# A change to a kernel

A Trainium2 kernel in Tile for eight cores. Each change is traced through the code before it is run; then its result is given, and at the end why.

## The inputs

From the reference program:

~~~python
kernel_name = 'mk_early_fusion_d1_tok_img768_r4_5a510f'
~~~

The reference program's inputs, by name, type and shape, before any split over the cores:

~~~text
x: bfloat16 [32, 3, 96, 96]
txt: bfloat16 [32, 77, 192]
L0_tok_offset_w: bfloat16 [512, 3, 16, 16]
L0_tok_offset_b: bfloat16 [512]
L0_tok_dconv_w: bfloat16 [192, 3, 16, 16]
L0_tok_bn_gamma: bfloat16 [192]
L0_tok_bn_beta: bfloat16 [192]
L0_attn_W_qkv: bfloat16 [192, 576]
L0_attn_b_qkv: bfloat16 [576]
L0_ffn_slots: bfloat16 [64, 192]
L0_ffn_scale: bfloat16 [64]
L0_ffn_fc1_weight: bfloat16 [64, 192, 768]
L0_ffn_fc1_bias: bfloat16 [64, 768]
L0_ffn_fc2_weight: bfloat16 [64, 768, 192]
L0_ffn_fc2_bias: bfloat16 [64, 192]
L0_ffn_norm_weight: bfloat16 [192]
~~~

## The kernel

This version passes the check below.

~~~python
import numpy as np
import ml_dtypes
import concourse.bass as bass
from concourse import mybir
from concourse.libnrt import PhysicalAddress
from concourse.replica_groups import get_dma_mask_from_physical, logical_to_physical_core_id
BF = mybir.dt.bfloat16
F32 = mybir.dt.float32
I32 = mybir.dt.int32
ACT = mybir.ActivationFunctionType
ALU = mybir.AluOpType
AX = mybir.AxisListType
ENG = mybir.EngineType
GROUPS = [list(range(8))]
CORES = ("core_a", "core_b", "hbm")
NB = 4
R = 2
XP = 100
TXT = 77
WP = 96
IMG = 36
T = IMG + TXT
D = 192
D1 = D + 1
EPS = 1e-5
LOGEXP = "natural_log_exp_and_others"
GELU = "gelu_and_others"
def input_shard_spec():
    return {
        "x": (CORES, None, None, None),
        "txt": (CORES, None, None),
        "L0_ffn_fc1_weight": (CORES, None, None),
        "L0_ffn_fc1_bias": (CORES, None),
        "L0_ffn_fc2_weight": (CORES, None, None),
        "L0_ffn_fc2_bias": (CORES, None),
    }
C_ID, C_SEL, C_NSEL, C_MASK, C_PERM = 0, 128, 224, 320, 320 + T
C_END = C_PERM + T + 1
def _constants():
    real = np.array([(i % 6) * 6 + i // 6 for i in range(IMG)] + list(range(IMG, T)))
    t, s = real[:, None], real[None, :]
    mask = np.where(s >= t, np.float32(0.99) ** np.maximum(s - t, 0).astype(np.float32), 0.0) / np.sqrt(np.float32(D))
    c = np.zeros((128, C_END), dtype=np.float32)
    c[:, :128] = np.eye(128)
    c[:T, C_MASK:C_MASK + T] = mask
    for b in range(NB):
        for ho in range(6):
            for q in range(4):
                c[b * 24 + ho * 4 + q, C_SEL + q * 24 + ho * 4 + b] = 1.0
    c[:, C_NSEL:C_NSEL + 96] = -c[:, C_SEL:C_SEL + 96]
    c[np.arange(T), C_PERM + real] = 1.0
    return c.astype(ml_dtypes.bfloat16)
def kernel(tc, ins, outs):
    nc = tc.nc
    V, S, P, G = nc.vector, nc.scalar, nc.tensor, nc.gpsimd
    out = outs[0]
    x, txt = ins["x"], ins["txt"]
    consts_d = nc.inline_tensor(_constants(), name="consts")
    with tc.tile_pool(name="sb", bufs=1) as sb, \
            tc.tile_pool(name="wk", bufs=4) as wk, \
            tc.tile_pool(name="ps", bufs=1, space=bass.MemoryType.PSUM) as ps, \
            tc.tile_pool(name="hbm", bufs=1, space=bass.MemoryType.DRAM) as hbm, \
            tc.manual_schedule(engines={ENG.Activation, ENG.DVE, ENG.PE, ENG.SP, ENG.Pool}):
        def bank(n=512, dt=F32, parts=128, name="t"):
            return ps.tile([parts, n], dt, name=name, tag="t", bufs=3)
        def one(tag, n=512, parts=128):
            return ps.tile([parts, n], F32, name=tag, tag=tag)
        st = sb.tile([WP, 3, 768], BF, name="st")
        V.memset(st[:, :, 0:192], 0.0)
        V.memset(st[:, 2:3, 576:768], 0.0)
        G.memset(st[:, 0:2, 576:768], 0.0)
        zt = sb.tile([128, 512], BF, name="zt")
        V.memset(zt[:], 0.0)
        cst = sb.tile([128, C_END], BF, name="cst")
        ow = sb.tile([128, 4, 768], BF, name="ow")
        owd = [ins["L0_tok_offset_w"][i * 256:(i + 1) * 256].rearrange("(q o) c h w -> o q (c h w)", q=2) for i in range(2)]
        nc.sync.dma_start(out=ow[:, 0:2, :], in_=owd[0])
        nc.scalar.dma_start(out=cst[:, 0:C_NSEL], in_=consts_d[:, 0:C_NSEL])
        ident = cst[:, 0:128]
        mask = cst[:T, C_MASK:C_MASK + T]
        sel = cst[:WP, C_SEL:C_SEL + 96]
        nsel = cst[:WP, C_NSEL:C_NSEL + 96]
        perm = cst[:T, C_PERM:C_PERM + T + 1]
        for b in range(NB):
            eng = (nc.sync, nc.scalar)[b % 2]
            p0 = b * 24
            xb = x[b].rearrange("c h w -> c (h w)")
            src = bass.AP(tensor=xb.tensor, offset=xb[0:1, 2 * 96:2 * 96 + 1].offset, ap=[[384, 22], [9216, 3], [1, 768]])
            eng.dma_start(out=st[p0 + 1:p0 + 23], in_=src)
        xe = x.rearrange("b c h w -> b c (h w)")
        G.dma_start(out=st[0:WP:24, :, 192:768], in_=xe[:, :, 0:576])
        G.dma_start(out=st[23:WP:24, :, 0:576], in_=xe[:, :, 90 * 96:96 * 96])
        nc.sync.dma_start(out=ow[:, 2:4, :], in_=owd[1])
        S.preload_act_table_set(LOGEXP)
        owT = sb.tile([97, 8, 512], BF, name="owT")
        nc.sync.dma_start(out=cst[:, C_NSEL:], in_=consts_d[:, C_NSEL:])
        nc.sync.dma_start(out=owT[96:97, 0, :], in_=ins["L0_tok_offset_b"].rearrange("(a n) -> a n", a=1))
        ofz = sb.tile([128, 4, 6, WP], BF, name="ofz")
        G.memset(ofz[:], 0.0)
        txs = sb.tile([TXT, NB, D], BF, name="txs")
        nc.sync.dma_start(out=txs[:], in_=txt.rearrange("b t d -> t b d"))
        dw = sb.tile([96, 2, 768], BF, name="dw")
        nc.sync.dma_start(out=dw[:], in_=ins["L0_tok_dconv_w"].rearrange("(h o) c y x -> o h (c y x)", h=2))
        wq = sb.tile([97, 2, 577], BF, name="wq")
        G.memset(wq[96:97, 1, :], 0.0)
        nc.sync.dma_start(out=wq[:96, :, 0:576], in_=ins["L0_attn_W_qkv"].rearrange("(h p) n -> p h n", h=2))
        nc.sync.dma_start(out=wq[96:97, 0, 0:576], in_=ins["L0_attn_b_qkv"].rearrange("(a n) -> a n", a=1))
        htok = sb.tile([T, NB, D1], BF, name="htok")
        gb = sb.tile([96, 2, 2], BF, name="gb")
        nc.sync.dma_start(out=gb[:, 0, :], in_=ins["L0_tok_bn_gamma"].rearrange("(h p) -> p h", h=2))
        nc.sync.dma_start(out=gb[:, 1, :], in_=ins["L0_tok_bn_beta"].rearrange("(h p) -> p h", h=2))
        nw = sb.tile([T, D], BF, name="nw")
        nc.sync.dma_start(out=nw[:], in_=ins["L0_ffn_norm_weight"].rearrange("(a n) -> a n", a=1).to_broadcast([T, D]))
        b2 = sb.tile([8, D], BF, name="b2")
        nc.sync.dma_start(out=b2[:], in_=ins["L0_ffn_fc2_bias"][:, :])
        w1 = sb.tile([97, 8, 2, 768], BF, name="w1")
        w2 = sb.tile([128, 8, 6, D], BF, name="w2")
        nc.sync.dma_start(out=w1[96:97, :, 0, :], in_=ins["L0_ffn_fc1_bias"].rearrange("(a s) n -> a s n", a=1))
        for s in range(8):
            nc.sync.dma_start(out=w1[:96, s], in_=ins["L0_ffn_fc1_weight"][s].rearrange("(h p) o -> p h o", h=2))
        for s in range(8):
            nc.sync.dma_start(out=w2[:, s], in_=ins["L0_ffn_fc2_weight"][s].rearrange("(j p) o -> p j o", j=6))
        epsv = sb.tile([128, 10], F32, name="epsv")
        eps_at = {}
        def const(val):
            if val not in eps_at:
                eps_at[val] = len(eps_at)
                V.memset(epsv[:, eps_at[val]:eps_at[val] + 1], val)
            return eps_at[val]
        SQ = float(np.sqrt(192.0))
        for val in (0.0, -1.0, EPS, EPS * EPS / (1 + EPS), D * EPS, float(np.log(SQ)), 1e-30, float(np.log(1e5))):
            const(val)
        def rsqrt(dst, src, eps, np_, gain=1.0):
            i, g = const(eps), const(0.0 if gain == 1.0 else float(np.log(gain)))
            S.activation(dst, src, ACT.Ln, bias=epsv[:np_, i:i + 1])
            S.activation(dst, dst, ACT.Exp, scale=-0.5, bias=epsv[:np_, g:g + 1])
        def keep_warm(n, cols=512, tag="sacc0"):
            w = one(tag) if tag else bank()
            for _ in range(n):
                P.matmul(w[:, 0:cols], zt[:, 0:128], zt[:, 0:cols], start=True, stop=True, skip_group_check=True)
        ones = sb.tile([T, 128], BF, name="ones")
        V.memset(ones[:], 1.0)
        onef = sb.tile([128, 1], F32, name="onef")
        V.memset(onef[:], 1.0)
        XD = sb.tile([WP, 8, 3, XP], BF, name="XD")
        YD = sb.tile([WP, 7, 3, XP], BF, name="YD")
        XY = sb.tile([WP, 7, 3, XP], BF, name="XY")
        for t_ in (XD, YD):
            f = t_[:].rearrange("p r c w -> p (r c) w")
            V.memset(f[:, :, 0:R], 0.0)
            V.memset(f[:, :, R + 95:XP], 0.0)
        xT = sb.tile([97, 6, 2, 4, 24], BF, name="xT")
        G.memset(xT[96:97, :, 0, 0, :], 1.0)
        slots = sb.tile([64, D], BF, name="slots")
        G.dma_start(out=slots[:], in_=ins["L0_ffn_slots"][:, :])
        sscale = sb.tile([64, 1], BF, name="sscale")
        G.dma_start(out=sscale[:], in_=ins["L0_ffn_scale"].rearrange("(s a) -> s a", a=1))
        dwr = sb.tile([96, 2, 768], BF, name="dwr")
        xh = sb.tile([97, 2, NB, T], BF, name="xh")
        G.memset(xh[96:97, 0], 1.0)
        yr = sb.tile([97, 8, 2, 8, NB], BF, name="yr")
        G.memset(yr[96:97, :, 0], 1.0)
        wT = sb.tile([96, 8, D], BF, name="wT")
        qT = sb.tile([96, 2, NB, T], BF, name="qT")
        kT = sb.tile([96, 2, NB, T], BF, name="kT")
        s1 = sb.tile([TXT, 2, NB], F32, name="s1")
        v1 = sb.tile([TXT, NB], F32, name="v1")
        g1 = sb.tile([TXT, NB], F32, name="g1")
        n1 = sb.tile([TXT, NB], F32, name="n1")
        junk = sb.tile([T, D], BF, name="junk")
        xt1 = sb.tile([TXT, NB, D], BF, name="xt1")
        ssq = sb.tile([64, 1], F32, name="ssq")
        sj = sb.tile([64, D], BF, name="sj")
        sl = sb.tile([64, D], BF, name="sl")
        slT = sb.tile([96, 2, 64], BF, name="slT")
        nm = sb.tile([TXT, NB], F32, name="nm")
        txc = sb.tile([TXT, NB, D1], BF, name="txc", tag="owr")
        wm = sb.tile([97, 2], F32, name="wm")
        b2T = sb.tile([128, 2, 8], BF, name="b2T")
        nws = sb.tile([T, D], BF, name="nws")
        def conv_weights(k4):
            pt = bank(1024, BF)
            for k in range(4):
                for h in range(2):
                    P.transpose(pt[:96, k * 192 + h * 96:k * 192 + h * 96 + 96],
                                dwr[:, h, (k4 * 4 + k) * 96:(k4 * 4 + k + 1) * 96], ident[:96, :96])
            S.copy(wT[:, k4 * 4:k4 * 4 + 4].rearrange("p k o -> p (k o)"), pt[:96, :768])
        def text_stats(b):
            S.activation(junk[:TXT], txs[:, b], ACT.Square, accum_out=s1[:, 1, b:b + 1])
            S.activation(junk[:TXT], txs[:, b], ACT.Copy, accum_out=s1[:, 0, b:b + 1])
        def text_var():
            V.tensor_scalar(nm[:], s1[:, 0], -1.0 / D, None, op0=ALU.mult)
            V.tensor_mul(v1[:], nm[:], nm[:])
            V.scalar_tensor_tensor(v1[:], s1[:, 1], 1.0 / D, v1[:], op0=ALU.mult, op1=ALU.subtract)
            V.tensor_scalar(ssq[:], ssq[:], 1e-10, None, op0=ALU.max)
        def text_rstd():
            rsqrt(g1[:], v1[:], EPS, TXT)
            rsqrt(ssq[:], ssq[:], 0.0, 64)
        def text_bias():
            V.tensor_mul(n1[:], nm[:], g1[:])
            V.tensor_mul(ssq[:], ssq[:], sscale[:])
        def text_norm():
            for b in range(NB):
                S.activation(xt1[:, b], txs[:, b], ACT.Identity, scale=g1[:, b:b + 1], bias=n1[:, b:b + 1])
            S.activation(sl[:], slots[:], ACT.Copy, scale=ssq[:])
            S.mul(nws[:], nw[:], float((1.0 + EPS) ** -0.5))
        def text_centre():
            for b in range(NB):
                S.activation(txc[:, b, 0:D], txs[:, b], ACT.Identity, bias=nm[:, b:b + 1])
            S.mul(txc[:, :, D], nm[:], -1.0)
            nc.sync.dma_start(out=htok[IMG:T], in_=txc[:])
        def centre_v():
            wv = wq[:, :, 384:576]
            V.tensor_reduce(wm[:], wv, axis=AX.X, op=ALU.add)
            V.tensor_scalar(wm[:], wm[:], 1.0 / D, None, op0=ALU.mult)
            V.tensor_sub(wv, wv, wm[:].unsqueeze(2).to_broadcast([97, 2, D]))
            V.tensor_copy(wq[:, :, 576], wm[:])
        def text_transpose():
            pt = bank(1024, BF)
            for h in range(2):
                for b in range(NB):
                    o0 = (h * NB + b) * 78
                    P.transpose(pt[:96, o0:o0 + TXT], xt1[:, b, h * 96:(h + 1) * 96], ident[:TXT, :TXT])
            pu = bank(1024, BF)
            for h in range(2):
                P.transpose(pu[:96, h * 64:h * 64 + 64], sl[:, h * 96:(h + 1) * 96], ident[:64, :64])
            P.transpose(pu[:, 128:136], b2[:, 0:128], ident[:8, :8])
            P.transpose(pu[:, 136:144], b2[:, 64:192], ident[:8, :8])
            return pt, pu
        def text_out(pt, pu):
            S.copy(xh[:96, :, :, IMG:T], pt[:96, 0:8 * 78].rearrange("p (h b t) -> p h b t", h=2, b=NB)[:, :, :, 0:TXT])
            S.copy(slT[:].rearrange("p h s -> p (h s)"), pu[:96, 0:128])
            S.copy(b2T[:].rearrange("p i s -> p (i s)"), pu[:, 128:144])
        def text_qk(which):
            dst = (qT, kT)[which]
            for h in range(2):
                pq = bank(NB * TXT, parts=96)
                for c in range(2):
                    kk = 97 - c
                    o0 = which * D + h * 96
                    P.matmul(pq[:], wq[:kk, c, o0:o0 + 96], xh[:kk, c, :, IMG:T], start=c == 0, stop=c == 1)
                (V.tensor_copy if h else S.copy)(dst[:, h, :, IMG:T], pq[:].rearrange("p (b t) -> p b t", b=NB))
        keep_warm(5, tag=None)
        owr = sb.tile([128, 4, 768], BF, name="owr", tag="owr")
        owp = {}
        def transpose_weights(o):
            V.tensor_copy(owr[:, o].rearrange("o (y c x) -> o y c x", c=3, y=16),
                          ow[:, o].rearrange("o (c y x) -> o y c x", c=3, y=16))
            owp[o] = bank(1024, BF) if o > 1 else ps.tile([128, 1024], BF, name="owp%d" % o, tag="off%d" % o)
            for k in range(8):
                P.transpose(owp[o][:96, k * 128:(k + 1) * 128], owr[:, o, k * 96:(k + 1) * 96], ident)
        def offset_weights(o):
            (V.tensor_copy if o % 2 else S.copy)(owT[:96, :, o * 128:(o + 1) * 128],
                                                 owp[o][:96, :].rearrange("p (k o) -> p k o", k=8))
        for o in range(2):
            transpose_weights(o)
        def spread(t4):
            return t4[:].rearrange("p w h (y c x) -> p (h y) c w x", y=2, c=3)
        def win(t, r0, c0):
            return t[:, r0:r0 + 4, :, c0:c0 + 96].rearrange("p y c (w x) -> p y c w x", w=6)
        sacc = [one("sacc%d" % i) for i in range(3)]
        def accumulate(pr, first, last, m):
            for wo in range(6):
                for kh in range(2):
                    slot = (wo % 2) * 2 + kh
                    P.matmul(sacc[wo // 2][:96, slot * 96:slot * 96 + 96], pr[:, wo, kh, :], m,
                             start=first and slot == 0, stop=last, skip_group_check=True)
        pr0 = sb.tile([WP, 6, 2, 96], BF, name="pr0")
        str_ = st[:].rearrange("p c (r w x) -> p r c w x", r=8, w=6)
        stv = st[:].rearrange("p c (r w) -> p c r w", r=8)
        offset_weights(0)
        G.tensor_sub(YD[:, :, :, R:R + 96].rearrange("p r c w -> p c r w"), stv[:, :, 1:8], stv[:, :, 0:7])
        for k in range(4):
            V.tensor_copy(spread(pr0)[:, k], str_[:, R + k])
        offset_weights(1)
        accumulate(pr0, True, False, sel)
        keep_warm(2, tag=None)
        for i in (1, 0, 2):
            (V.tensor_copy if i == 1 else S.copy)(
                xT[:96, 2 * i:2 * i + 2].rearrange("p a b c d -> p (a b c d)"), sacc[i][:96, 0:384])
        offp = []
        d = sb.tile([WP, 2, 384], BF, name="d")
        def offsets_out(qo, first=True, last=True):
            for wo in range(6):
                P.matmul(offp[wo // 4][:, (wo % 4) * 128:(wo % 4 + 1) * 128], ofz[:, qo, wo, :], ident,
                         start=first and qo == 0 and wo % 4 == 0, stop=last and qo == 3, skip_group_check=True)
        def offsets_in(qo):
            pt = bank(144)
            k = 0
            for q in range(4):
                for kh in range(2):
                    kk = 97 if k == 0 else 96
                    P.matmul(pt[:], owT[:kk, k, qo * 128:(qo + 1) * 128], xT[:kk, :, kh, q, :],
                             start=k == 0, stop=k == 7)
                    k += 1
            return (ofz[:, qo].rearrange("p w (b h q) -> p w h b q", b=4, h=6)[:, :, :, :, qo],
                    pt[:].rearrange("p (w h b) -> p w h b", w=6, h=6))
        taken = offsets_in(0)
        S.copy(*taken)
        transpose_weights(2)
        transpose_weights(3)
        V.tensor_sub(XD[:, :, :, R:R + 95].rearrange("p r c w -> p c r w"), stv[:, :, :, 1:96], stv[:, :, :, 0:95])
        V.tensor_copy(XD[:, :, :, R - 1:R].rearrange("p r c w -> p c r w"), stv[:, :, :, 0:1])
        V.tensor_scalar(XD[:, :, :, R + 95:R + 96].rearrange("p r c w -> p c r w"), stv[:, :, :, 95:96], -1.0, None, op0=ALU.mult)
        offset_weights(2)
        offset_weights(3)
        V.tensor_sub(XY[:, :, :, 0:XP - 1], XD[:, 1:8, :, 0:XP - 1], XD[:, 0:7, :, 0:XP - 1])
        centre_v()
        offp += [one("off0", parts=WP), one("off1", parts=WP)]
        for qo in range(4):
            if qo < 3:
                taken = offsets_in(qo + 1)
            offsets_out(qo)
            if qo < 3:
                S.copy(*taken)
        keep_warm(9, tag=None)
        text_stats(0)
        dv = d[:].rearrange("p y (k w j) -> p y k w j", k=4, w=6)
        for yx in range(2):
            S.copy(dv[:, yx, :, 0:4], offp[0][:, 0:512].rearrange("p (w k j y) -> p y k w j", w=4, k=4, j=16)[:, yx])
            V.tensor_copy(dv[:, yx, :, 4:6], offp[1][:, 0:256].rearrange("p (w k j y) -> p y k w j", w=2, k=4, j=16)[:, yx])
        rp = sb.tile([WP, 4, 2, 384], BF, name="rp")
        V.tensor_scalar(rp[:, 0], d[:], 0.0, 1.0, op0=ALU.max, op1=ALU.min)
        V.tensor_scalar(rp[:, 1], d[:], 0.0, -1.0, op0=ALU.min, op1=ALU.max)
        m1 = const(-1.0)
        S.activation(rp[:, 2], d[:], ACT.Relu, bias=epsv[:WP, m1:m1 + 1])
        S.activation(rp[:, 3], d[:], ACT.Relu, scale=-1.0, bias=epsv[:WP, m1:m1 + 1])
        far = sb.tile([WP, 2], F32, name="far")
        both = sb.tile([WP, 2, 384], BF, name="both")
        bjunk = sb.tile([WP, 2, 384], BF, name="bjunk")
        bprod = sb.tile([WP, 384], BF, name="bprod")
        def far_flags():
            S.activation(both[:], d[:], ACT.Abs)
            S.activation(both[:], both[:], ACT.Relu, bias=epsv[:WP, m1:m1 + 1])
            S.activation(bjunk[:], both[:], ACT.Relu, bias=epsv[:WP, m1:m1 + 1], accum_out=far[:, 1:2])
        def far_both():
            V.tensor_mul(bprod[:], both[:, 0], both[:, 1])
            S.activation(bjunk[:, 0], bprod[:], ACT.Copy, accum_out=far[:, 0:1])
        fs = sb.tile([1, 2], F32, name="fs")
        fi = sb.tile([1, 1], I32, name="fi")
        def far_sum():
            farp.append(bank(2, parts=1))
            P.matmul(farp[0][:], onef[:WP], far[:], start=True, stop=True)
        def far_level():
            V.tensor_scalar(fs[:], farp[0][:], 0.0, None, op0=ALU.is_gt)
            V.scalar_tensor_tensor(fi[:], fs[:, 1:2], 2.0, fs[:, 0:1], op0=ALU.mult, op1=ALU.add)
        farp = []
        def text_rest():
            for b in (1, 2, 3):
                text_stats(b)
            S.activation(sj[:], slots[:], ACT.Square, accum_out=ssq[:])
        def conv_order():
            for h in range(2):
                S.copy(dwr[:, h].rearrange("o (y c x) -> o y c x", c=3, y=16),
                              dw[:, h].rearrange("o (c y x) -> o y c x", c=3, y=16))
        gaps = {0: far_flags, 1: conv_order, 2: text_rest, 5: far_both, 6: lambda: conv_weights(0), 7: lambda: conv_weights(1),
                8: far_sum, 9: text_var, 10: text_rstd, 11: far_level, 12: lambda: (text_bias(), text_norm(), text_centre())}
        shift = [0, -1, 1, -2]
        wgt = sb.tile([WP, 4, 4, 384], BF, name="wgt")
        def cross(i, j):
            return win(XY, R + shift[i], R + shift[j]), wgt[:, i, j, :], (i == 3) != (j == 3)
        def weights(i, j0, j1):
            V.tensor_mul(wgt[:, i, j0:j1], rp[:, j0:j1, 1, :], rp[:, i, 0, :].unsqueeze(1).to_broadcast([WP, j1 - j0, 384]))
        def product(eng, term, name):
            img, w, neg = term
            pr = wk.tile([WP, 6, 2, 96], BF, name=name, bufs=2 if eng is G else 4)
            wb = w.rearrange("p (k w x) -> p k w x", k=4, w=6).unsqueeze(2).to_broadcast([WP, 4, 3, 6, 16])
            eng.tensor_mul(spread(pr), img, wb)
            return pr, nsel if neg else sel
        xs_ = [(win(XD, R, R + shift[j]), rp[:, j, 1, :], j == 3) for j in range(4)]
        ys_ = [(win(YD, R + shift[j], R), rp[:, j, 0, :], j == 3) for j in range(4)]
        on_pool = [(None, ys_[1]), (None, ys_[2]), (None, ys_[3]), (1, cross(1, 2)), (1, cross(1, 3)), (2, cross(2, 1))]
        have = {None}
        on_vec = [xs_[0], xs_[1], ys_[0], (0, 0, 4), cross(0, 0), cross(0, 1), (1, 0, 4), xs_[2], xs_[3], cross(0, 2), cross(0, 3),
                  (2, 0, 2), cross(1, 0), cross(1, 1), (3, 0, 2), cross(2, 0), cross(3, 0), cross(3, 1)]
        tv, tp, n = 0.0, 0.0, 0
        pooled = []
        def feed_pool(count):
            nonlocal tp
            for _ in range(count):
                tp += 2.45
                pooled.append((tp, product(G, on_pool.pop(0)[1], "prp")))
        def drain_pool(now):
            while pooled and pooled[0][0] <= now:
                pr, m = pooled.pop(0)[1]
                accumulate(pr, False, False, m)
        feed_pool(2)
        for item in on_vec:
            if len(item) == 3 and isinstance(item[0], int):
                weights(*item)
                have.add(item[0])
                tv += 0.9
                continue
            tv += 0.68
            pr, m = product(V, item, "pr")
            drain_pool(tv)
            accumulate(pr, False, False, m)
            if on_pool and len(pooled) < 2 and on_pool[0][0] in have:
                feed_pool(1)
            if n in gaps:
                gaps[n]()
            n += 1
        assert not on_pool
        drain_pool(1e9)
        def far_samples():
            fb = sb.tile([WP, 6144], F32, name="fb", tag="og")
            d32, cur, hat = (fb[:, i * 768:(i + 1) * 768].rearrange("p (y n) -> p y n", y=2) for i in range(3))
            acc, tmp = (fb[:, 2304 + i * 1152:3456 + i * 1152].rearrange("p (w h n) -> p w h n", w=6, h=2) for i in range(2))
            for half in range(2):
                for qo in range(4):
                    oz, op_ = offsets_in(qo)
                    if half:
                        V.tensor_sub(oz, op_, oz)
                    else:
                        V.tensor_copy(oz, op_)
                for qo in range(4):
                    offsets_out(qo, half == 0, half == 1)
            d3 = d32.rearrange("p y (k w j) -> p y k w j", k=4, w=6)
            for yx in range(2):
                V.tensor_copy(d3[:, yx, :, 0:4], offp[0][:, 0:512].rearrange("p (w k j y) -> p y k w j", w=4, k=4, j=16)[:, yx])
                V.tensor_copy(d3[:, yx, :, 4:6], offp[1][:, 0:256].rearrange("p (w k j y) -> p y k w j", w=2, k=4, j=16)[:, yx])
            V.tensor_scalar(d32, d32, 97.0, -97.0, op0=ALU.min, op1=ALU.max)
            top = sb.tile([WP, 1], F32, name="top")
            topb = sb.tile([WP, 1], BF, name="topb")
            V.tensor_reduce(top[:], d32.rearrange("p y n -> p (y n)"), axis=AX.X, op=ALU.max, apply_absolute_value=True)
            V.tensor_copy(topb[:], top[:])
            pt = bank(WP, parts=1)
            P.matmul(pt[:], topb[:], ident[:WP, :WP], start=True, stop=True)
            mf = sb.tile([1, 1], F32, name="mf")
            mi = sb.tile([1, 1], I32, name="mi")
            mb_ = sb.tile([1, 1], BF, name="mb_")
            ms = sb.tile([WP, 1], F32, name="ms")
            V.tensor_reduce(mf[:], pt[:], axis=AX.X, op=ALU.max)
            V.tensor_scalar(mf[:], mf[:], 2.5, 97.0, op0=ALU.add, op1=ALU.min)
            V.tensor_copy(mi[:], mf[:])
            V.tensor_copy(mb_[:], mi[:])
            pt = bank(1, parts=WP)
            P.matmul(pt[:], ones[0:1, :WP], mb_[:], start=True, stop=True)
            V.tensor_copy(ms[:], pt[:])
            reach = nc.values_load(mi[0:1, 0:1], min_val=0, max_val=97)
            FP, PW = 97, 290
            FN = 112640
            xpad = hbm.tile([12, FN], BF, name="xpad")
            xi = xpad[:, FP * PW:FP * PW + 96 * PW].rearrange("c (h w) -> c h w", w=PW)[:, :, FP:FP + 96]
            wide = xpad[:].rearrange("c n -> (c n)").rearrange("(p n) -> p n", p=128)
            for n0 in range(0, 10560, 512):
                n1_ = min(10560, n0 + 512)
                nc.sync.dma_start(out=wide[:, n0:n1_], in_=zt[:, 0:n1_ - n0])
            nc.sync.dma_start(out=xi, in_=x.rearrange("b c h w -> (b c) h w"))
            wn = wgt[:].rearrange("p i j n -> p (i j n)")
            V.memset(wn, 0.0)
            V.memset(acc, 0.0)
            V.tensor_scalar(cur[:, 0], d32[:, 0], ms[:], None, op0=ALU.add)
            span = reach * 2 + 1
            with tc.For_i(0, span, 1) as i:
                V.scalar_tensor_tensor(hat[:, 0], cur[:, 0], -1.0, cur[:, 0], op0=ALU.mult, op1=ALU.max)
                V.tensor_scalar(hat[:, 0], hat[:, 0], -1.0, 1.0, op0=ALU.mult, op1=ALU.add)
                V.tensor_scalar(cur[:, 0], cur[:, 0], -1.0, None, op0=ALU.add)
                V.tensor_scalar(cur[:, 1], d32[:, 1], ms[:], None, op0=ALU.add)
                with tc.For_i(0, span, 1) as j:
                    at = (i + FP - reach) * PW + (j + FP - reach)
                    for b in range(NB):
                        nc.sync.dma_start(
                            out=wn[b * 24:b * 24 + 24, 0:3480].rearrange("p (c f) -> p c f", c=3),
                            in_=xpad[b * 3:b * 3 + 3, bass.ds(at, 96 * PW)].rearrange("c (p f) -> p c f", p=24))
                    V.scalar_tensor_tensor(hat[:, 1], cur[:, 1], -1.0, cur[:, 1], op0=ALU.mult, op1=ALU.max)
                    V.tensor_scalar(hat[:, 1], hat[:, 1], -1.0, 1.0, op0=ALU.mult, op1=ALU.add)
                    V.tensor_scalar(cur[:, 1], cur[:, 1], -1.0, None, op0=ALU.add)
                    V.tensor_scalar(hat[:, 1], hat[:, 1], 0.0, None, op0=ALU.max)
                    V.scalar_tensor_tensor(hat[:, 1], hat[:, 0], 0.0, hat[:, 1], op0=ALU.max, op1=ALU.mult)
                    V.tensor_mul(tmp.rearrange("p w h (y c x) -> p (h y) c w x", y=2, c=3),
                                 wn[:, 0:3480].rearrange("p (c r w) -> p r c w", c=3, r=4)[:, :, :, 0:96].rearrange(
                                     "p r c (w x) -> p r c w x", w=6),
                                 hat[:, 1].rearrange("p (k w x) -> p k w x", k=4, w=6).unsqueeze(2).to_broadcast([WP, 4, 3, 6, 16]))
                    V.tensor_add(acc, acc, tmp)
            pr = wk.tile([WP, 6, 2, 96], BF, name="pr")
            V.tensor_copy(pr[:], acc)
            accumulate(pr, True, True, sel)
        level = nc.values_load(fi[0:1, 0:1], min_val=0, max_val=3)
        with tc.If(level > 0):
            for i in (2, 3):
                weights(i, 2, 4)
            for i in (2, 3):
                for j in (2, 3):
                    corner = i == 2 and j == 2
                    pr, m = product(G if corner else V, cross(i, j), "prp" if corner else "pr")
                    if corner:
                        late = pr, m
                    else:
                        accumulate(pr, False, False, m)
            accumulate(late[0], False, True, late[1])
            with tc.If(level > 1):
                far_samples()
        sT = sb.tile([96, 6, 2, 4, 24], BF, name="sT")
        for i in range(3):
            (V.tensor_copy if i == 1 else S.copy)(
                sT[:, 2 * i:2 * i + 2].rearrange("p a b c d -> p (a b c d)"), sacc[i][:96, 0:384])
        text = text_transpose()
        keep_warm(2, tag="off0")
        text_out(*text)
        yp = [one("off1", 144, 96), one("sacc1", 144, 96)]
        for h in range(2):
            for k in range(8):
                P.matmul(yp[h][:], wT[:, k, h * 96:(h + 1) * 96], sT[:, :, k % 2, k // 2, :], start=k == 0, stop=k == 7)
        bst = sb.tile([96, 12], F32, name="bst")
        bsr = sb.tile([96, 8, 12], F32, name="bsr")
        for h in range(2):
            V.bn_stats(bst[:, h * 6:(h + 1) * 6], yp[h][:])
        for which in range(2):
            text_qk(which)
        keep_warm(10, tag="sacc0")
        with tc.collective(replica_groups=GROUPS, shared_outs=[bsr[:]], sems=1) as cc:
            inc = cc.remote_dma_broadcast_einops(bsr[:], bst[:], remote_sem=cc.sems[0], repeat="R p f -> S p R f")
            cc.wait_inc(cc.sems[0], inc, acquire=[bsr[:]])
        T1 = T + 1
        U = T1 // 2
        og = sb.tile([U, NB, 8, 2 * D], BF, name="og", tag="og")
        G.memset(og[:], 0.0)
        mv = sb.tile([96, 2, 2], F32, name="mv")
        for h in range(2):
            V.bn_aggr(mv[:, h], bsr[:, :, h * 6:(h + 1) * 6])
        bsc = sb.tile([96, 2], F32, name="bsc")
        bbi = sb.tile([96, 2], F32, name="bbi")
        rsqrt(bsc[:], mv[:, :, 1], EPS, 96)
        S.preload_act_table_set(GELU)
        V.tensor_mul(bsc[:], bsc[:], gb[:, 0, :])
        V.tensor_mul(bbi[:], mv[:, :, 0], bsc[:])
        V.tensor_sub(bbi[:], gb[:, 1, :], bbi[:])
        hT = sb.tile([96, 2, NB, IMG], BF, name="hT")
        for h in range(2):
            S.activation(hT[:, h].rearrange("p b i -> p i b"), yp[h][:].rearrange("p (i b) -> p i b", b=NB),
                         ACT.Gelu, bias=bbi[:, h:h + 1], scale=bsc[:, h:h + 1])
        S.preload_act_table_set(LOGEXP)
        NI = NB * IMG
        sm = bank(NI, parts=96)
        for h in range(2):
            P.matmul(sm[:], ones[:96, :96], hT[:, h], start=h == 0, stop=h == 1)
        keep_warm(3, tag="sacc1")
        xc = sb.tile([96, 2, NI], BF, name="xc")
        sq = sb.tile([96, 2, NI], BF, name="sq")
        for h in range(2):
            V.scalar_tensor_tensor(xc[:, h], sm[:], -1.0 / D, hT[:, h].rearrange("p b t -> p (b t)"), op0=ALU.mult, op1=ALU.add)
        V.tensor_mul(sq[:], xc[:], xc[:])
        vr = bank(NI, parts=96)
        for h in range(2):
            P.matmul(vr[:], ones[:96, :96], sq[:, h], start=h == 0, stop=h == 1)
        pm = bank(NB, parts=IMG)
        for b in range(NB):
            for h in range(2):
                P.matmul(pm[:, b:b + 1], hT[:, h, b, :], ones[:96, 0:1], start=h == 0, stop=h == 1)
        pt = bank(1024, BF)
        for b in range(NB):
            for h in range(2):
                P.transpose(pt[:IMG, b * D + h * 96:b * D + h * 96 + 96], xc[:, h, b * IMG:(b + 1) * IMG], ident[:96, :96])
        keep_warm(2, tag="sacc1")
        rs = sb.tile([96, NI], F32, name="rs")
        rsqrt(rs[:], vr[:], D * EPS, 96, SQ)
        S.copy(htok[0:IMG, :, 0:D], pt[:IMG, 0:NB * D].rearrange("p (b d) -> p b d", b=NB))
        S.mul(htok[0:IMG, :, D], pm[:], 1.0 / D)
        for h in range(2):
            V.tensor_mul(xh[:96, h, :, 0:IMG], xc[:, h].rearrange("p (b t) -> p b t", b=NB),
                         rs[:].rearrange("p (b t) -> p b t", b=NB))
        for which, dst in ((0, qT), (1, kT)):
            pq = bank(2 * NI, parts=96)
            for h in range(2):
                for c in range(2):
                    kk = 97 - c
                    o0 = which * D + h * 96
                    P.matmul(pq[:, h * NI:(h + 1) * NI], wq[:kk, c, o0:o0 + 96], xh[:kk, c, :, 0:IMG], start=c == 0, stop=c == 1)
            (S.copy if which else V.tensor_copy)(dst[:, :, :, 0:IMG], pq[:].rearrange("p (h b t) -> p h b t", h=2, b=NB))
        pairs = ((0, 1), (2, 3))
        v = sb.tile([T, NB, D1], BF, name="v")
        pp = sb.tile([T, NB, T], BF, name="pp")
        for pr2, bs in enumerate(pairs):
            pv = one("sacc%d" % (1 + pr2), 2 * D1, T)
            for i, b in enumerate(bs):
                for c in range(2):
                    kk = 97 - c
                    P.matmul(pv[:, i * D1:(i + 1) * D1], xh[:kk, c, b, :], wq[:kk, c, 384:577], start=c == 0, stop=c == 1)
            scp = bank(2 * T, parts=T)
            for i, b in enumerate(bs):
                for c in range(2):
                    P.matmul(scp[:, i * T:(i + 1) * T], kT[:, c, b, :], qT[:, c, b, :], start=c == 0, stop=c == 1)
            S.copy(v[:, bs[0]:bs[0] + 2].rearrange("p b d -> p (b d)"), pv[:])
            V.tensor_mul(pp[:, bs[0]:bs[0] + 2], scp[:].rearrange("p (b s) -> p b s", b=2),
                         mask.unsqueeze(1).to_broadcast([T, 2, T]))
        h2p = [one("off0", parts=T), one("off1", parts=T)]
        for pr2, bs in enumerate(pairs):
            for i, b in enumerate(bs):
                o = h2p[pr2][:, i * D1:(i + 1) * D1]
                P.matmul(o, ident[:T, :T], htok[:, b, :], start=True, stop=False)
                P.matmul(o, pp[:, b, :], v[:, b, :], start=False, stop=True)
        keep_warm(8, tag="sacc1")
        h2 = sb.tile([T, NB, D], BF, name="h2")
        hm = sb.tile([T, NB], F32, name="hm")
        vs = sb.tile([T, NB], F32, name="vs")
        gbig = sb.tile([T, NB], F32, name="gbig")
        un = sb.tile([T, NB, D], BF, name="un")
        xn = sb.tile([T, NB, D], BF, name="xn")
        ju = sb.tile([T, D], BF, name="ju")
        nrm = sb.tile([T, NB], F32, name="nrm")
        dgt = sb.tile([T, NB, T], BF, name="dgt")
        tokT = sb.tile([96, 2, NB, T], BF, name="tokT")
        def hc(pr2):
            return h2p[pr2][:, 0:2 * D1].rearrange("p (b d) -> p b d", b=2)
        for pr2, bs in enumerate(pairs):
            V.tensor_mul(un[:, bs[0]:bs[0] + 2], hc(pr2)[:, :, 0:D], nws[:].unsqueeze(1).to_broadcast([T, 2, D]))
            for i, b in enumerate(bs):
                S.activation(junk[:], hc(pr2)[:, i, 0:D], ACT.Square, accum_out=vs[:, b:b + 1])
        for b in range(NB):
            V.scalar_tensor_tensor(ju[:], un[:, b], 1.0, un[:, b], op0=ALU.mult, op1=ALU.mult, accum_out=nrm[:, b:b + 1])
        i0, i1 = const(EPS * EPS / (1 + EPS)), const(float(np.log(1e5)))
        S.activation(vs[:], vs[:], ACT.Ln, scale=1.0 / D, bias=epsv[:T, i0:i0 + 1])
        S.activation(gbig[:], vs[:], ACT.Exp, scale=-0.5, bias=epsv[:T, i1:i1 + 1])
        rsqrt(nrm[:], nrm[:], 1e-30, T)
        tkp = []
        for pr2, bs in enumerate(pairs):
            tkp.append(bank(4 * T, parts=96))
            for i, b in enumerate(bs):
                V.tensor_scalar(dgt[:, b], ident[:T, :T], nrm[:, b:b + 1], gbig[:, b:b + 1], op0=ALU.mult, op1=ALU.min)
                for h in range(2):
                    o0 = (h * 2 + i) * T
                    P.matmul(tkp[pr2][:, o0:o0 + T], un[:, b, h * 96:(h + 1) * 96], dgt[:, b], start=True, stop=True)
            (V.tensor_copy if pr2 else S.copy)(tokT[:, :, bs[0]:bs[0] + 2, :],
                                               tkp[pr2][:].rearrange("p (h b t) -> p h b t", h=2, b=2))
        lst = [bank(2 * T, parts=64) for _ in range(2)]
        lts = [one("sacc0", 256, T), one("sacc2", 256, T)]
        dm = sb.tile([64, NB], F32, name="dm")
        dg = sb.tile([64, NB, 64], BF, name="dg")
        for pr2, bs in enumerate(pairs):
            bb = slice(bs[0], bs[0] + 2)
            for c in range(2):
                P.matmul(lst[pr2][:], slT[:, c, :], tokT[:, c, bb, :], start=c == 0, stop=c == 1)
            V.tensor_reduce(dm[:, bb], lst[pr2][:].rearrange("p (b t) -> p b t", b=2), axis=AX.X, op=ALU.max, negate=True)
        for b in range(NB):
            for c in range(2):
                P.matmul(lts[0][:, b * 64:(b + 1) * 64], tokT[:, c, b, :], slT[:, c, :], start=b == 0 and c == 0, stop=False,
                         skip_group_check=True)
        for bs in pairs:
            bb = slice(bs[0], bs[0] + 2)
            V.tensor_mul(dg[:, bb], ident[:64, :64].unsqueeze(1).to_broadcast([64, 2, 64]),
                         dm[:, bb].unsqueeze(2).to_broadcast([64, 2, 64]))
            for b in bs:
                P.matmul(lts[0][:, b * 64:(b + 1) * 64], ones[:64, :T], dg[:, b, :], start=False, stop=b == NB - 1,
                         skip_group_check=True)
        for b in range(NB):
            V.tensor_scalar(xn[:, b], un[:, b], gbig[:, b:b + 1], 1e-5, op0=ALU.mult, op1=ALU.mult)
        for b in range(NB):
            for c in range(2):
                P.matmul(lts[1][:, b * 64:(b + 1) * 64], tokT[:, c, b, :], slT[:, c, :], start=c == 0, stop=c == 1)
        de = sb.tile([T, NB, 64], BF, name="de")
        S.activation(de[:].rearrange("p b s -> p (b s)"), lts[0][:], ACT.Exp)
        dsp = bank(256, parts=96)
        P.matmul(dsp[:], ones[:T, :96], de[:].rearrange("p b s -> p (b s)"), start=True, stop=True)
        yps = bank(512, parts=96)
        for h in range(2):
            for b in range(NB):
                o0 = (h * NB + b) * 64
                P.matmul(yps[:, o0:o0 + 64], xn[:, b, h * 96:(h + 1) * 96], de[:, b, :], start=True, stop=True)
        dsr = sb.tile([96, 256], F32, name="dsr")
        S.activation(dsr[:], dsp[:], ACT.Ln)
        S.activation(dsr[:], dsr[:], ACT.Exp, scale=-1.0)
        keep_warm(10, tag="sacc0")
        cm = sb.tile([T, NB], F32, name="cm")
        V.tensor_reduce(cm[:], lts[1][:].rearrange("p (b s) -> p b s", b=NB), axis=AX.X, op=ALU.max, negate=True)
        ys = sb.tile([96, 8, 2, 8, NB], BF, name="ys")
        for h in range(2):
            V.tensor_mul(ys[:, :, h].rearrange("p S s b -> p b S s"),
                         yps[:, h * 256:(h + 1) * 256].rearrange("p (b S s) -> p b S s", b=NB, S=8),
                         dsr[:].rearrange("p (b S s) -> p b S s", b=NB, S=8))
        with tc.collective(replica_groups=GROUPS, shared_outs=[yr[:]], sems=1) as cc:
            inc = cc.remote_dma_broadcast_einops(
                yr[:96].rearrange("p R h s b -> p R (h s b)"), ys[:].rearrange("p S h s b -> p S (h s b)"),
                remote_sem=cc.sems[0], rearrange="R p S f -> S p R f")
            cc.wait_inc(cc.sems[0], inc, acquire=[yr[:]])
        ce = sb.tile([T, NB, 64], BF, name="ce")
        cs = sb.tile([T, NB], F32, name="cs")
        cn = sb.tile([T, NB, 64], BF, name="cn")
        for b in range(NB):
            S.activation(ce[:, b], lts[1][:, b * 64:(b + 1) * 64], ACT.Exp, bias=cm[:, b:b + 1], accum_out=cs[:, b:b + 1])
        S.preload_act_table_set(GELU)
        V.reciprocal(cs[:], cs[:])
        V.tensor_mul(cn[:], ce[:], cs[:].unsqueeze(2).to_broadcast([T, NB, 64]))
        cT = sb.tile([64, NB, T1], BF, name="cT")
        pt = bank(512, parts=64)
        for b in range(NB):
            P.matmul(pt[:, b * T1:(b + 1) * T1], cn[:, b], perm, start=True, stop=True)
        V.tensor_copy(cT[:].rearrange("p b t -> p (b t)"), pt[:, 0:NB * T1])
        for i in range(2):
            V.tensor_copy(hm[:, 2 * i:2 * i + 2], hc(i)[:, :, D])
            V.tensor_tensor(h2[:, 2 * i:2 * i + 2], hc(i)[:, :, 0:D], hm[:, 2 * i:2 * i + 2].unsqueeze(2).to_broadcast([T, 2, D]),
                            op=ALU.add)
        hg = sb.tile([128, 8, 6, 32], BF, name="hg", tag="owr")
        for sp in range(4):
            f1 = bank()
            for si in range(2):
                s = 2 * sp + si
                for j in range(6):
                    o0 = si * 192 + j * 32
                    for c in range(2):
                        kk = 97 - c
                        P.matmul(f1[:, o0:o0 + 32], w1[:kk, s, c, j * 128:(j + 1) * 128],
                                 yr[:kk, :, c, s, :], start=c == 0, stop=c == 1)
            S.activation(hg[:, 2 * sp:2 * sp + 2].rearrange("p s j b -> p (s j b)"), f1[:, 0:384], ACT.Gelu)
        cuts = ((0, 0, 128), (64, 64, 64))
        y2s = [sb.tile([128, 8, 8, NB], BF, name="y2s%d" % i) for i in range(2)]
        y2r = [sb.tile([128, 8, 8, NB], BF, name="y2r%d" % i) for i in range(2)]
        y2c = sb.tile([64, NB, D], BF, name="y2c")
        with tc.collective(replica_groups=GROUPS, shared_outs=[y2r[0][:], y2r[1][64:128]], sems=2) as cc:
            for i, (d0, p0, n) in enumerate(cuts):
                y2p = bank(256)
                for s in range(8):
                    for j in range(6):
                        P.matmul(y2p[:, s * 32:(s + 1) * 32], w2[:, s, j, d0:d0 + 128], hg[:, s, j, :],
                                 start=j == 0, stop=j == 5)
                V.tensor_add(y2s[i][p0:].rearrange("p S s b -> p s S b"),
                             y2p[p0:].rearrange("p (s S b) -> p s S b", s=8, S=8),
                             b2T[p0:, i].unsqueeze(2).unsqueeze(3).to_broadcast([n, 8, 8, NB]))
                inc = cc.remote_dma_broadcast_einops(
                    y2r[i][p0:].rearrange("p R s b -> p R (s b)"), y2s[i][p0:].rearrange("p S s b -> p S (s b)"),
                    remote_sem=cc.sems[i], rearrange="R p S f -> S p R f")
            fos = [one(t_, parts=U) for t_ in ("sacc0", "sacc1", "sacc2", "off0")]
            for b in range(NB):
                for k in range(2):
                    P.matmul(fos[b][:, k * D:(k + 1) * D], perm[:, k:T1:2], h2[:, b, :], start=k == 0, stop=False,
                             skip_group_check=True)
            for i in range(2):
                cc.wait_inc(cc.sems[i], inc, acquire=[y2r[i][cuts[i][1]:]])
        for i, (d0, p0, n) in enumerate(cuts):
            pt = bank(512, BF, parts=64)
            for b in range(NB):
                P.transpose(pt[:, b * n:(b + 1) * n], y2r[i][p0:, :, :, b].rearrange("p R s -> p (R s)"), ident[p0:, p0:])
            (S.copy if i else V.tensor_copy)(y2c[:, :, i * 128:i * 128 + n], pt[:, 0:NB * n].rearrange("p (b d) -> p b d", b=NB))
        ot = sb.tile([U, NB, 2, D], BF, name="ot")
        def to_root(arm, r):
            base = arm.logical - arm.logical % 8
            root = logical_to_physical_core_id(base, arm.node_id_4)
            return root, get_dma_mask_from_physical(logical_to_physical_core_id(base + r, arm.node_id_4), root)
        with tc.collective(replica_groups=GROUPS, shared_outs=[og[:]], sems=NB) as cc:
            for b in range(NB):
                fo = fos[b]
                for k in range(2):
                    P.matmul(fo[:, k * D:(k + 1) * D], cT[:, b, k:T1:2], y2c[:, b], start=False, stop=k == 1,
                             skip_group_check=True)
                (V.tensor_copy if b % 2 else S.copy)(ot[:, b].rearrange("p k d -> p (k d)"), fo[:, 0:2 * D])
            for arm in tc.SwitchCoreId([ENG.Pool]):
                rank = arm.logical % 8
                if rank:
                    root, mask_ = to_root(arm, rank)
                    pa = PhysicalAddress.from_phys(root, node_id=arm.node_id_4)
                    for i in range(NB):
                        cc.remote_dma(og[:, i, rank], ot[:, i].rearrange("p k d -> p (k d)"), remote_sem=cc.sems[i], pid=pa.pnc, routing_id=pa.rid, dma_engine_mask=mask_)
                else:
                    cc.wait_entry_barrier(synchronizes=[og[:]])
                    total = sum(to_root(arm, r)[1].bit_count() for r in range(1, 8))
                    for i in range(NB):
                        cc.wait_inc(cc.sems[i], total, acquire=[og[:, i]])
        ow_ = out[:, :, :].tensor
        for b in range(NB):
            eng = (nc.sync, nc.scalar)[b % 2]
            eng.dma_start(out=bass.AP(tensor=ow_, offset=b * T * D, ap=[[2 * D, U - 1], [1, 2 * D]]),
                          in_=ot[0:U - 1, b].rearrange("p k d -> p (k d)"))
        nc.sync.dma_start(out=out[0:NB, T - 1:T, :].rearrange("b t d -> t b d"), in_=ot[U - 1:U, :, 0, :])
        for b in range(NB):
            src = bass.AP(tensor=ow_, offset=(NB + b) * T * D, ap=[[2 * D, U - 1], [NB * T * D, 7], [1, 2 * D]])
            (nc.sync, nc.scalar)[b % 2].dma_start(out=src, in_=og[0:U - 1, b, 1:8, :])
        for b in range(NB):
            (nc.sync, nc.scalar)[b % 2].dma_start(out=out.rearrange("(r b) t d -> b t r d", r=8)[b, T - 1:T, 1:8, :],
                                                  in_=og[U - 1:U, b, 1:8, 0:D])
~~~

## The check

Each version is built for the chip and then run in the instruction-level simulator with its race detector on. The run must end, and the outputs must be finite and agree with the reference within bounds. A version can fail by a data race, a semaphore race, a deadlock, NaN or inf, wrong values, a read of memory that it has not written, or a refusal by the build. The simulator fills memory that was never written with NaN and refuses most reads of bytes that still belong to an earlier tile. Tile gives a tile its slot at its first write; tiles of one tag take their slots in the order in which the code first writes them, while other ready work may be reordered; a deadlock over slots is found when the kernel is built. The race detector takes semaphore waits and drains, with what follows from them, as order. Queue order serves between TensorE's matmuls and transposes, except in the row-tile case below; on another engine it does not order a compute instruction's write after an earlier compute instruction's read, whatever the distance. It also counts as data races, when nothing orders them, two engines on one PSUM bank and 32-partition quadrant, reads included; two matmuls from different row tiles of one tiling mode into one bank and quadrant; and two Pool instructions in which different Q7 cores both read or both write the same 16 partitions, the cores being counted from each operand's start partition. A wait on an engine's compute instruction covers its earlier compute instructions. Most reads of SBUF or PSUM bytes last written under another tensor's name are refused, padding included.

## Change 1, to the kernel above

~~~diff
--- before.py
+++ after.py
@@ -239,7 +239,7 @@
                     kk = 97 - c
                     o0 = which * D + h * 96
                     P.matmul(pq[:], wq[:kk, c, o0:o0 + 96], xh[:kk, c, :, IMG:T], start=c == 0, stop=c == 1)
-                (V.tensor_copy if h else S.copy)(dst[:, h, :, IMG:T], pq[:].rearrange("p (b t) -> p b t", b=NB))
+                S.copy(dst[:, h, :, IMG:T], pq[:].rearrange("p (b t) -> p b t", b=NB))
         keep_warm(5, tag=None)
         owr = sb.tile([128, 4, 768], BF, name="owr", tag="owr")
         owp = {}
@@ -476,6 +476,7 @@
             pr = wk.tile([WP, 6, 2, 96], BF, name="pr")
             V.tensor_copy(pr[:], acc)
             accumulate(pr, True, True, sel)
+        text = text_transpose()
         level = nc.values_load(fi[0:1, 0:1], min_val=0, max_val=3)
         with tc.If(level > 0):
             for i in (2, 3):
@@ -495,8 +496,6 @@
         for i in range(3):
             (V.tensor_copy if i == 1 else S.copy)(
                 sT[:, 2 * i:2 * i + 2].rearrange("p a b c d -> p (a b c d)"), sacc[i][:96, 0:384])
-        text = text_transpose()
-        keep_warm(2, tag="off0")
         text_out(*text)
         yp = [one("off1", 144, 96), one("sacc1", 144, 96)]
         for h in range(2):
@@ -603,21 +602,30 @@
         tokT = sb.tile([96, 2, NB, T], BF, name="tokT")
         def hc(pr2):
             return h2p[pr2][:, 0:2 * D1].rearrange("p (b d) -> p b d", b=2)
+        def var_sum(b):
+            S.activation(junk[:], hc(b // 2)[:, b % 2, 0:D], ACT.Square, accum_out=vs[:, b:b + 1])
         for pr2, bs in enumerate(pairs):
             V.tensor_mul(un[:, bs[0]:bs[0] + 2], hc(pr2)[:, :, 0:D], nws[:].unsqueeze(1).to_broadcast([T, 2, D]))
-            for i, b in enumerate(bs):
-                S.activation(junk[:], hc(pr2)[:, i, 0:D], ACT.Square, accum_out=vs[:, b:b + 1])
-        for b in range(NB):
+        for b in (2, 3):
             V.scalar_tensor_tensor(ju[:], un[:, b], 1.0, un[:, b], op0=ALU.mult, op1=ALU.mult, accum_out=nrm[:, b:b + 1])
+        var_sum(0)
+        for b in (0, 1):
+            S.activation(junk[:], un[:, b], ACT.Square, accum_out=nrm[:, b:b + 1])
+        for b in (1, 2, 3):
+            var_sum(b)
         i0, i1 = const(EPS * EPS / (1 + EPS)), const(float(np.log(1e5)))
+        rsqrt(nrm[:], nrm[:], 1e-30, T)
         S.activation(vs[:], vs[:], ACT.Ln, scale=1.0 / D, bias=epsv[:T, i0:i0 + 1])
         S.activation(gbig[:], vs[:], ACT.Exp, scale=-0.5, bias=epsv[:T, i1:i1 + 1])
-        rsqrt(nrm[:], nrm[:], 1e-30, T)
+        V.tensor_tensor(nrm[:], nrm[:], gbig[:], op=ALU.min)
         tkp = []
         for pr2, bs in enumerate(pairs):
             tkp.append(bank(4 * T, parts=96))
             for i, b in enumerate(bs):
-                V.tensor_scalar(dgt[:, b], ident[:T, :T], nrm[:, b:b + 1], gbig[:, b:b + 1], op0=ALU.mult, op1=ALU.min)
+                if i:
+                    S.activation(dgt[:, b], ident[:T, :T], ACT.Copy, scale=nrm[:, b:b + 1])
+                else:
+                    V.tensor_scalar(dgt[:, b], ident[:T, :T], nrm[:, b:b + 1], None, op0=ALU.mult)
                 for h in range(2):
                     o0 = (h * 2 + i) * T
                     P.matmul(tkp[pr2][:, o0:o0 + T], un[:, b, h * 96:(h + 1) * 96], dgt[:, b], start=True, stop=True)
@@ -660,7 +668,7 @@
         dsr = sb.tile([96, 256], F32, name="dsr")
         S.activation(dsr[:], dsp[:], ACT.Ln)
         S.activation(dsr[:], dsr[:], ACT.Exp, scale=-1.0)
-        keep_warm(10, tag="sacc0")
+        keep_warm(7, tag="sacc0")
         cm = sb.tile([T, NB], F32, name="cm")
         V.tensor_reduce(cm[:], lts[1][:].rearrange("p (b s) -> p b s", b=NB), axis=AX.X, op=ALU.max, negate=True)
         ys = sb.tile([96, 8, 2, 8, NB], BF, name="ys")
@@ -764,6 +772,4 @@
         for b in range(NB):
             src = bass.AP(tensor=ow_, offset=(NB + b) * T * D, ap=[[2 * D, U - 1], [NB * T * D, 7], [1, 2 * D]])
             (nc.sync, nc.scalar)[b % 2].dma_start(out=src, in_=og[0:U - 1, b, 1:8, :])
-        for b in range(NB):
-            (nc.sync, nc.scalar)[b % 2].dma_start(out=out.rearrange("(r b) t d -> b t r d", r=8)[b, T - 1:T, 1:8, :],
-                                                  in_=og[U - 1:U, b, 1:8, 0:D])
+        nc.sync.dma_start(out=out.rearrange("(r b) t d -> t b r d", r=8)[T - 1:T, :, 1:8, :], in_=og[U - 1:U, :, 1:8, 0:D])
~~~

### Trace

1. The diff, hunk by hunk.
 - `text_qk`: the copy out of `pq` for `h` = 1 moves from VectorE to ScalarE, into `qT`/`kT`.
 - `text = text_transpose()` moves ahead of `values_load(fi...)` and the `If`. It takes two tiles of PSUM tag "t" (`bufs=3`).
 - The old call and `keep_warm(2, tag="off0")` go away.
 - `var_sum` is new. The squares of `un` for b = 0, 1 go to ScalarE with `accum_out=nrm`, and VectorE keeps b = 2, 3. `rsqrt(nrm)` now comes before the `vs` chain, and a VectorE `min` with `gbig` is added.
 - `dgt` loses its `op1=ALU.min`, and odd `i` goes to ScalarE with `scale=nrm[...]`.
 - `keep_warm(10)` becomes 7 on "sacc0".
 - Four output DMAs for token T-1 become one, from `og[U-1:U, :, 1:8, 0:D]`.

2. `text_qk`. `pq` is [96, 308] fp32, 1232 bytes, one bank. ScalarE may read PSUM and writes bf16 to SBUF here, and the same instruction already ran for `h` = 0. Halves `h` = 0 and 1 of `dst` are disjoint. The matmul of the next `pq` needs one of three slots, released by ScalarE copies that depend only on earlier matmuls. That leaves no cycle.

3. Are the inputs of `text_transpose` written at its new place? It reads `xt1`, `sl`, `b2` and `ident`. `text_norm` writes `xt1` and `sl` in `gaps[12]`. `on_vec` has 18 entries, four of them `weights` triples, so n runs 0 to 13 and gap 12 runs in the loop. `text_rstd` is at 10 and `text_var` at 9. All precede the call, and `b2` is loaded by DMA at the start. The reads are of written bytes.

4. Slots of "t" across the `If`. `pt` and `pu` now hold two of the three slots until `text_out`, which stands after the `If`. `farp[0]` held one, and its last reader is `far_level` at gap 11, before the call, so its slot is free by then. Inside, `weights`, `product` and `accumulate` use SBUF and the "sacc" tags, with no "t" tile.

5. `far_samples` does use "t". `offsets_in(qo)` takes a `bank(144)`, writes it with 8 matmuls, and VectorE copies or subtracts it into `ofz` at once. On each trip of either half only one such tile is live: the PE waits for the previous VectorE reader, which needs nothing later from the PE. Then `bank(WP, parts=1)` is read by `V.tensor_reduce` before `bank(1, parts=WP)` is first written, as `mb_` depends on that reduce. `offsets_out` writes `offp`, tags "off0" and "off1". The peak inside is one tile, plus two held: three of three.

6. Would the held pair block the single free slot if slots were handed out in strict rotation? Slots of a tag come from a free pool, not by turn, so the free slot is reused. `text_out` frees both after the `If`, and nothing within the `If` waits on it. The suspicion does not grow into a deadlock.

7. Bank and bit state. `pt` and `pu` occupy their own banks while `sacc` groups accumulate elsewhere. The Trainium skill's PSUM page confines a bit clear to the bank and quadrants written, so transposes cannot disturb the sums in "sacc". The 77-column transposes start at multiples of 78, an even index, so the extra half-word falls into the gap column, which `text_out` skips with `0:TXT`.

8. Removed `keep_warm(2, tag="off0")`. It only wrote a throwaway tile. The next "off0" user is `h2p[0]`, which now takes the slot straight from `offp[0]`; Tile's release covers the readers of `offp[0]`, in the `If` and before it. No data wait disappears with it. `yp[0]` uses "off1" as before.

9. The sums. `var_sum(b)` reads `hc(b // 2)[:, b % 2]`: b = 0, 1 from `h2p[0]`, b = 2, 3 from `h2p[1]`, the same cells as the old loop. `vs` columns 0, 1, 2, 3 are all written before the Ln. `nrm` columns 2 and 3 come from VectorE, 0 and 1 from ScalarE; the union is the whole tile before `rsqrt` reads it. `un` for all b is written by the two `V.tensor_mul` calls first. `junk` is [T, D] bf16 and only discarded.

10. Two engines on one PSUM bank here: VectorE's `un` multiply and ScalarE's `var_sum` both read `h2p[pr2]`. They access one tile, so Tile serialises the same-bank pair. The new `Square` of `un` reads SBUF only.

11. Arithmetic. Before: diagonal min(nrm, gbig); off the diagonal min(0, gbig) = 0, as `gbig` is an Exp and positive. After: `nrm` = min(nrm, gbig), then `ident` × `nrm`, with the same diagonal and zeros. With bias 1e-30 `nrm` stays finite, about 1e15 at most, so 0 × `nrm` is 0. `gbig` is written before the `min`; the later `xn` use is untouched. `nrm` has no other reader.

12. Operands: `ACT.Copy` with a [T, 1] fp32 pointer scale has the form `S.activation(sl[:], slots[:], ACT.Copy, scale=ssq[:])` already uses. `tensor_scalar` with `None` and one op is also used. ScalarE order is dgt[1], copy of `tkp[0]`, dgt[3]; the copy waits on matmuls needing dgt[0] and dgt[1], both earlier. No circular wait.

13. The last DMA. The destination view "t b r d" sliced is [1, 4, 7, 192]; the source `og[56:57, :, 1:8, 0:192]` is [1, 4, 7, 192] too, matching b and r in order. Dropping the unit dim leaves 4 × 7 runs of 192. The four `src` writes cover tokens 0 to 111; this covers 112. `og` is zeroed by `G.memset` and each `og[:, i]` is acquired by `wait_inc` in the collective, all four before this read. A single DMA names each destination element once.

14. `keep_warm(7)` writes a throwaway "sacc0" tile after `lts[0]`, with fewer matmuls and the same slot rule.

15. Weighing: nothing found reaches a fault. The riskiest new access is the pair `pt`, `pu` held over the `If` while `far_samples` needs "t"; it is closed by its one-at-a-time reads `V.tensor_copy(oz, op_)` and `V.tensor_sub(oz, op_, oz)`, which leave the third slot cycling. The forecast is that the version passes.

Verdict before the run: it passes the check (chance of passing: 86 in 100).

### Result

The version deadlocked.

~~~text
concourse.bass_interp.DeadlockException: Deadlock detected!
Tile t_828 (needed by I-767, BassTileConditionalBlock from kernel.py::481) is waiting for a slot of tag 't' (without tag= or offset=, a tile's tag is its name) of pool 'ps' (bufs=3); only 2 of that tag's slots are held (by t_739, t_748), but this control-flow block can't start until as many are free as its body uses.
If the tiles on a line above must be live at the same time, raise bufs= for their tag or give some of them another tag.
Core 0, ins I-1112, InstTensorCopy from kernel.py::497 deadlocked waiting for instruction I-816, InstMatmult from kernel.py::266 to complete in instruction I-1112
Core 0, ins I-1112, InstTensorCopy from kernel.py::497 deadlocked waiting for instruction I-1100, InstMatmult from kernel.py::266 to complete in instruction I-1112
Core 0, ins I-1112, InstTensorCopy from kernel.py::497 deadlocked waiting for instruction I-767, BassTileConditionalBlock from kernel.py::481 to start in instruction I-1112
Core 0, ins I-1113, InstTensorCopy from kernel.py::497 deadlocked wai
~~~

## Trying a fix

The message says that t_828 of tag 't' is needed by I-767, the block at line 481, `with tc.If(level > 0):`. That block cannot start until as many slots are free as its body uses; t_739 and t_748 hold two of three. Those are likely `pt` and `pu` of `text_transpose()`, which change 1 moved ahead of the block while their only reader, `text_out(*text)`, stayed behind it. `far_samples` inside takes ten 't' tiles in turn, so one free slot is not enough, whatever their lifetimes. Lines 497 and 266, the `sT` copies and `accumulate`'s matmul, only wait behind the block; the last line is cut. Reading both tiles before the block frees their slots. All eight banks are assigned, so a new tag has none; moving `text_out` up keeps the early transposes.

~~~diff
--- before.py
+++ after.py
@@ -478,4 +478,5 @@
             accumulate(pr, True, True, sel)
         text = text_transpose()
+        text_out(*text)
         level = nc.values_load(fi[0:1, 0:1], min_val=0, max_val=3)
         with tc.If(level > 0):
@@ -497,5 +498,4 @@
             (V.tensor_copy if i == 1 else S.copy)(
                 sT[:, 2 * i:2 * i + 2].rearrange("p a b c d -> p (a b c d)"), sacc[i][:96, 0:384])
-        text_out(*text)
         yp = [one("off1", 144, 96), one("sacc1", 144, 96)]
         for h in range(2):
~~~

With `text_out` ahead of the `If`, the three copies release `pt` and `pu`, and no 't' tile stays live into the block, as in the passing kernel. The copies write `xh`, `slT` and `b2T`, which nothing in the block touches, and their inputs come only from earlier transposes. No bank or SBUF space is added. The remaining risk is a fault hidden behind the deadlock, in the reordered norms or the merged output DMA; neither shows one by reading. Chance of passing: 88 in 100.

The patched version was refused by the build.

~~~text
ValueError: Unable to balance aps with more than 3 dims for APs out and og_1172 with shapes [4, 7, 1, 192] and [1, 4, 7, 192]; aps [[21696, 4], [86784, 7], [1, 1], [1, 192]] and [[12288, 1], [3072, 4], [384, 7], [1, 192]]
Generated at kernel.py:775
ant_traceback:   File "test.py", line 543, in test_kernel
_ret = kernel(tc, ins, outs)
File "kernel.py", line 775, in kernel
nc.sync.dma_start(out=out.rearrange("(r b) t d -> t b r d", r=8)[T - 1:T, :, 1:8, :], in_=og[U - 1:U, :, 1:8, 0:D])
I-3799:  SP DMACopy wait:S[DMAHW6_88]>=128 wait:S[collective_5_88]>=80 wait:S[collective_7_88]>=80 out=[sym_ap(out)] in=[sym_ap(og_1172)] queue=qSPDynamicHW mode=Copy oob_is_err=True cce_op=AluOpType.bypass single_packet=False ant_dge_precooked=False  update:S[DMAHW6_88]+=16 layer=timed_kernel
~~~

### A second try, on top of the first

The first try's deadlock no longer shows; a second fault of change 1 does. The build refuses I-3799 at line 775, the single DMA for token T-1 that replaced four. Its source `og[U - 1:U, :, 1:8, 0:D]` has steps 12288 for the one partition, 3072 over b, 384 over ranks and 1 over 192 elements. Ranks 1 to 7 cover 7 of 8, so b does not merge with rank, as 7 × 384 is not 3072, and only 192 of each 384 are taken. The output has 21696 and 86784, two separate steps again. With the partition that makes four dims against a limit of three; trace step 13 dropped the unit dim. Fixing b leaves [1, 7, 192]; any b range above one has four dims, so the four DMAs of the kernel return.

~~~diff
--- before.py
+++ after.py
@@ -773,3 +773,5 @@
             src = bass.AP(tensor=ow_, offset=(NB + b) * T * D, ap=[[2 * D, U - 1], [NB * T * D, 7], [1, 2 * D]])
             (nc.sync, nc.scalar)[b % 2].dma_start(out=src, in_=og[0:U - 1, b, 1:8, :])
-        nc.sync.dma_start(out=out.rearrange("(r b) t d -> t b r d", r=8)[T - 1:T, :, 1:8, :], in_=og[U - 1:U, :, 1:8, 0:D])
+        for b in range(NB):
+            (nc.sync, nc.scalar)[b % 2].dma_start(out=out.rearrange("(r b) t d -> b t r d", r=8)[b, T - 1:T, 1:8, :],
+                                                  in_=og[U - 1:U, b, 1:8, 0:D])
~~~

Each restored DMA has the partition, seven ranks and 192 elements, three dims on both sides, the form that the passing kernel builds. Together they write token 112 for ranks 1 to 7 once each, from `og[:, b]` after its count. The earlier move of `text_out` stays. The refusal stopped the run before the simulator, so the reordered norms, the `min` on `nrm` and the split `dgt` are still untried; by reading they keep the values. Chance of passing: 90 in 100.

The patched version passed the check.

The run confirms that the patched version, not run on a chip, passes. The patch cures both faults; the change's single output DMA is given up. The move of `text_out` was run without the restored DMAs and met the refusal in place of the deadlock, so t_739 and t_748 were `pt` and `pu`; the restored DMAs were run only on top of it. Against "only wait behind the block", the message names line 266's matmuls only as what I-1112 waits for.

## Why change 1 failed

Tile schedules an `If` as a discrete unit, and by the message this one needs its body's 't' slots free before it starts. In the earlier passing kernel both text calls stood after it; change 1 left `pt` and `pu` in two of the three slots. The message does not print how many slots the body uses, only that the one left free is too few.

By the refusal, a DMA whose two sides need more than three dims cannot be balanced; an SBUF source's single partition counts. The four DMAs had kept to that.

Both faults stop the build, so nothing reaches a chip.

The trace in hindsight. Step 6 went wrong: "the free slot is reused" and "nothing within the `If` waits on it". It let the body's tiles take turns in the one remaining slot while the block ran. Step 5's "three of three" measured peak liveness inside the body, but the block needs its slots before it starts. Step 15 named the right pair and closed it with that same reuse.

Step 13 went wrong at "Dropping the unit dim": the source keeps its partition of one, so `og[U-1:U, :, 1:8, 0:D]` has four dims, and the build refused the DMA once the deadlock was gone. The first try named this DMA as a risk and then cleared it by reading. The slice `1:8` of eight ranks showed that b and rank could not merge in the source.

Steps 3 and 4 hold: the inputs of `text_transpose` are written at the new place, and `farp[0]` is free by then. The patched version ran the reordered norms and passed.

To carry over. When a tile's producer moves before a Tile `If` and its last reader stays after it, compare the slots left free in that tag with the slots that the body uses for tiles first written in it, nested blocks included, since the block must have them before it starts; that the body's tiles could take turns in fewer slots does not let it start. When DMAs are merged, count the dims that each side needs, at most three, with the SBUF partition kept, even where it is one.
